# A change to a kernel

A Trainium2 kernel in raw Bass. Each change is traced through the code before it is run; then its result is given, and at the end why.

## The inputs

From the reference program:

~~~python
kernel_name = 'mk_flamingo_gated_d2_seqx_r4_02cdb5'
~~~

The reference program's inputs, by name, type and shape:

~~~text
x: float32 [16, 256, 256]
ctx_1024: float32 [16, 256, 256]
mask_B_ik0: int32 [16]
g_xattn: float32 [2]
g_ffn: float32 [2]
L0_xattn_Wq: float32 [256, 256]
L0_xattn_Wk: float32 [256, 256]
L0_xattn_Wv: float32 [256, 256]
L0_xattn_bv: float32 [256]
L0_xattn_Wo: float32 [256, 256]
L0_xattn_bo: float32 [256]
L0_ffn_gate_w: float32 [8, 256]
L0_ffn_up_w: float32 [8, 256, 256]
L0_ffn_up_b: float32 [8, 256]
L0_ffn_down_w: float32 [8, 256, 256]
L0_ffn_down_b: float32 [8, 256]
L0_ffn_sh_up_w: float32 [256, 256]
L0_ffn_sh_up_b: float32 [256]
L0_ffn_sh_down_w: float32 [256, 256]
L0_ffn_sh_down_b: float32 [256]
L1_xattn_W_q: float32 [256, 256]
L1_xattn_W_k: float32 [256, 256]
L1_xattn_W_v: float32 [256, 256]
L1_xattn_W_o: float32 [256, 256]
L1_ffn_Wp: float32 [256, 256]
L1_ffn_sim_matrix: float32 [8, 256]
L1_ffn_temperature: float32 []
L1_ffn_W1: float32 [8, 256, 1024]
L1_ffn_b1: float32 [8, 1024]
L1_ffn_W2: float32 [8, 1024, 256]
L1_ffn_b2: float32 [8, 256]
~~~

## The kernel

This version passes the check below. Parts that the changes do not touch are left out, as marked.

~~~python
from contextlib import ExitStack, nullcontext
import concourse.bass as bass
from concourse import mybir
P = 128
F32 = mybir.dt.float32
F32R = mybir.dt.float32r
BF16 = mybir.dt.bfloat16
I32 = mybir.dt.int32
U32 = mybir.dt.uint32
ALU = mybir.AluOpType
ACT = mybir.ActivationFunctionType
AX_X = mybir.AxisListType.X
# ... lines 13 to 15 left out
class Step:
    def __init__(self, pair, off, count):
        self.pair, self.off, self.count = pair, off, count
    def at(self, d):
        return self.pair * 2 + (self.off + d)
    def half(self, d):
        return self.pair + (self.off + d) // 2
    def par(self, d):
        return (self.off + d) % 2
    def has(self, d):
        return not isinstance(self.pair, int) or 0 <= self.at(d) < self.count
# ... lines 27 to 29 left out
def pipeline(eng, step, count, first, last, head, tail, while_below=None):
# ... lines 31 to 40 left out
def need(eng, sem, value, base=0):
    if isinstance(value, int) and value <= 0:
        return
    eng.wait_ge(sem, value + base)
# ... lines 45 to 49 left out
class Resident:
    def __init__(self, nc, ctx, tokens, width):
        def sb(name, shape, dt):
            return ctx.enter_context(nc.sbuf_tensor(name, shape, dt))
        self.x = sb("x_rows", [P, tokens // P, width], F32)
        self.ident = sb("ident", [P, P], F32)
# ... lines 56 to 59 left out
        self.tanh_gates = sb("tanh_gates", [P, 4], F32)
# ... lines 61 to 66 left out
def setup_phase(nc, keep, g_xattn, g_ffn):
    with ExitStack() as ctx:
# ... lines 69 to 73 left out
        def _(sp):
            for n, g in enumerate((g_xattn, g_ffn)):
                row = g.rearrange("(a n) -> a n", a=1)
                sp.dma_start(gates[:, 2 * n:2 * n + 2], row.to_broadcast((P, 2))).then_inc(gates_loaded, 16)
        @block.scalar
        def _(act):
            act.wait_ge(gates_loaded, 32)
            nc.scalar.activation(keep.tanh_gates[:], gates[:], ACT.Tanh)
        @block.gpsimd
        def _(pool):
            nc.gpsimd.memset(keep.ident[:], 0.0).then_inc(idents_cleared, 1)
            nc.gpsimd.memset(keep.ident16[:], 0.0).then_inc(idents_cleared, 1)
            pool.wait_ge(idents_cleared, 2)
            for ident in (keep.ident, keep.ident16):
                nc.gpsimd.affine_select(out=ident[:], in_=ident[:], compare_op=ALU.not_equal, fill=1.0,
                                        base=0, pattern=[[-1, P]], channel_multiplier=1)
    clear_semaphores(nc, [gates_loaded, idents_cleared])
TS = 256
# ... lines 92 to 104 left out
        def sb(name, shape, dt=F32):
            return ctx.enter_context(nc.sbuf_tensor(tag + name, shape, dt))
# ... lines 107 to 114 left out
class ExpertWeights:
    def __init__(self, nc, ctx, layer, D, F):
        tag = f"t{layer}_"
        def sb(name, shape, dt=F32):
            return ctx.enter_context(nc.sbuf_tensor(tag + name, shape, dt))
        def sem(name):
            s = ctx.enter_context(nc.semaphore(tag + name))
            self.all_sems.append(s)
            return s
# ... lines 124 to 132 left out
    def load_first(self, eng, up_w, down_w, down_b):
# ... lines 134 to 136 left out
        eng.dma_start(self.down_bias[:], row.to_broadcast((P,) + tuple(down_b.shape))).then_inc(self.bias_loaded, 16)
def layer_phase(nc, keep, routed, layer, x_in, ctx_in, lens, weights, biases, F, up_b, gate, shared, load_experts, xs, x_acc):
    B, S, D = ctx_in.shape
    H, HD = 16, D // 16
    KC, TC = D // P, S // P
    causal = soft = layer == 0
    scale = HD ** -0.5
    PAIRS = ((0, 0), (1, 0), (2, 0), (0, 1), (1, 1), (0, 2))
    STACK = HD * len(PAIRS)
    MASK_ROWS = 0 if causal else 2
    MAX_ROW = STACK + MASK_ROWS
    HH = H // 2
    VW = 2 * HD
    GH = P // VW
    GROUPS = H // GH
    NP = 2 * GH
    PAD = VW - HD
    gate_col = layer
# ... lines 155 to 164 left out
    with ExitStack() as ctx:
        def sb(name, shape, dt=F32):
            return ctx.enter_context(nc.sbuf_tensor(f"a{layer}_" + name, shape, dt))
# ... lines 168 to 171 left out
        def sem(name):
            s = ctx.enter_context(nc.semaphore(f"a{layer}_" + name))
            all_sems.append(s)
            return s
# ... lines 176 to 183 left out
        assert HH * HD == P
        ctx_rows = pair("ctx_rows", [P, TC, D])
# ... lines 186 to 194 left out
        qk = sb("qk", [P, 2 * KC, S])
# ... lines 196 to 199 left out
        v_pad = pair("v_pad", [P, PAD + TC * H * VW])
        ones_pad = sb("ones_pad", [P, PAD + HD + PAD])
        row_max = sb("row_max", [P, TC, H])
        max_rest = sb("max_rest", [P, TC, H])
        max_parts = sb("max_parts", [P, TC, 2, 3, HH], BF16)
        max_t = [pair(f"max_t{half}_", [3 * HH, S], BF16) for half in range(2)]
        probs = [sb(f"probs{n}", [P, 512]) for n in range(NP - 4)] + [w_rows[:, n].rearrange("p c d -> p (c d)") for n in range(4)]
        wo_rows = probs[0][:].rearrange("p (o m n half d) -> p o m n half d", o=KC, m=KC, n=GH, half=2)
        wo_t = sb("wo_t", [P, KC, D])
        den_recip = sb("den_recip", [P, KC, S])
        heads_t = pair("heads_t", [P, KC, S])
# ... lines 211 to 217 stand in the diff
            lens_f = sb("lens_f", [P, B])
            iota_t = sb("iota_t", [P, S])
            neg_col = sb("neg_col", [P, 1])
            valid = sb("valid", [P, S])
            mask_row = pair("mask_row", [P, S], BF16)
        rows = [rsb(f"rows{n}", [P, 2, TC, ROW]) for n in range(2)]
        r_stats = rsb("stats", [P, TC, 6])
        r_mean_var = rsb("mean_var", [P, TC, 2])
# ... lines 226 to 295 left out
        stage = [ctx.enter_context(nc.psum_tensor(f"a{layer}_stage{n}", [P, 512], F32)) for n in range(2)]
        scores = [ctx.enter_context(nc.psum_tensor(f"a{layer}_scores{n}", [P, 512], F32)) for n in range(2)]
        scores_t = [ctx.enter_context(nc.psum_tensor(f"a{layer}_scores_t{n}", [P, 512], F32)) for n in range(2)]
        pv = [ctx.enter_context(nc.psum_tensor(f"a{layer}_pv{n}", [P, 512], F32)) for n in range(2)]
        w_loaded = sem("w_loaded")
        w_turned = sem("w_turned")
        w_hi_done = sem("w_hi_done")
        w_ready = sem("w_ready")
        wo_ready = sem("wo_ready")
        consts_loaded = sem("consts_loaded")
        ones_filled = sem("ones_filled")
        consts_step = sem("consts_step")
# ... lines 308 to 313 stand in the diff
        mean_done = sem("mean_done")
        eps_added = sem("eps_added")
        rstd_done = sem("rstd_done")
        xn_ready = sem("xn_ready")
        x_biased = sem("x_biased")
        xn_turned = sem("xn_turned")
        ctx_turned = sem("ctx_turned")
        xn_hi_done = sem("xn_hi_done")
        ctx_hi_done = sem("ctx_hi_done")
# ... lines 323 to 325 left out
        k_done = sem("k_done")
        v_done = sem("v_done")
        q_ready = sem("q_ready")
        k_ready = sem("k_ready")
        v_ready = sem("v_ready")
# ... lines 331 to 347 left out
        pv_done = sem("pv_done")
# ... lines 349 to 389 left out
        x_stored = rsem("x_stored")
        if soft:
            sh_x_biased = rsem("sh_x_biased")
            sh_up_done = rsem("sh_up_done")
            sh_bent = rsem("sh_bent")
            sh_hidden_ready = rsem("sh_hidden_ready")
            sh_down_done = rsem("sh_down_done")
            sh_added = rsem("sh_added")
# ... lines 398 to 404 stand in the diff
        STACK_DMAS = 2 * len(PAIRS) + (0 if causal else 1)
        FIRST, LAST, HEAD, TAIL = -3, B + 1, 7, 8
        def w_view(w, n):
            return w[:, n].rearrange("p c (o d h) -> p (c o) d h", o=KC, d=HD) if n < 2 else w[:, n].rearrange("p c d -> p (c d)")
        def stage_view(n):
            return stage[n % 2][:].rearrange("p (c h d) -> p c d h", c=KC * KC, d=HD) if n < 2 else stage[n % 2][:]
        def x_rows(b):
            at = b * TC
            return keep.x[:, at:at + TC, :] if isinstance(b, int) else keep.x[:, bass.ds(at, TC), :]
        block = ctx.enter_context(nc.Block())
        @block.sync
        def _(sp):
            for n, w in enumerate(weights):
                sp.dma_start(w_rows[:, n], w.rearrange("(c p) d -> p c d", p=P)).then_inc(w_loaded, 16)
            for b in range(2):
                sp.dma_start(keep.x[:, TC * b:TC * b + TC, :], x_tiles[b]).then_inc(x_loaded[b], 16)
# ... lines 421 to 428 stand in the diff
            sp.dma_start(up_b_rows[:], up_b.rearrange("e (c p) -> (e c) p", p=P)).then_inc(r_loaded, 16)
            if soft:
                sh_up_w, sh_up_b, sh_down_w, sh_down_b = shared
                sp.dma_start(gate_rows[:], gate[0]).then_inc(r_loaded, 16)
                sp.dma_start(sh_up[:], sh_up_w.rearrange("(c p) f -> p c f", p=P)).then_inc(r_loaded, 16)
                sp.dma_start(sh_down[:], sh_down_w.rearrange("(c p) d -> p c d", p=P)).then_inc(r_loaded, 16)
                sp.dma_start(sh_up_b_rows[:], sh_up_b.rearrange("(c p) -> c p", p=P)).then_inc(r_loaded, 16)
                sp.dma_start(sh_down_bias[:], sh_down_b.rearrange("(a d) -> a d", a=1).to_broadcast((P, D))).then_inc(r_loaded, 16)
            else:
# ... lines 438 to 440 left out
                sp.dma_start(temp[:], temperature.rearrange("(a d) -> a d", a=1).to_broadcast((P, 1))).then_inc(r_loaded, 16)
# ... lines 442 to 446 left out
            def step(i):
                if i.has(5):
                    need(sp, stats_done, i.at(3) + 1)
                    sp.dma_start(x_rows(i.at(5)), x_tiles[i.at(5)]).then_inc(x_loaded[i.par(5)], 16)
                if i.has(4):
                    need(sp, ctx_turned, i.at(2) + 1)
                    sp.dma_start(ctx_rows[i.par(4)][:], ctx_tiles[i.at(4)]).then_inc(ctx_loaded[i.par(4)], 16)
                if i.has(2):
                    p = i.par(2)
                    need(sp, parts_ready, i.at(2) + 1)
                    for half in range(2):
# ... lines 458 to 460 left out
                        for q, k in PAIRS:
                            sp.dma_start(q_stack[p][at:at + HD, hs, :], parts[p][:, half, q, :]).then_inc(stacked[half][p], 16)
                            sp.dma_start(k_stack[p][at:at + HD, hs, :], parts[p][:, KC + half, k, :]).then_inc(stacked[half][p], 16)
                            at += HD
                        if not causal:
                            row = mask_row[p][STACK:STACK + 2, :].unsqueeze(1).to_broadcast((2, HH, S))
# ... lines 467 to 478 left out
        def _(pool):
# ... lines 480 to 484 left out
            if causal:
# ... lines 486 to 504 left out
            def rstd_of(b):
                pool.wait_ge(mean_done, b + 1)
                nc.gpsimd.tensor_tensor(var_eps[:], mean_var[:, :, 1], eps[:], ALU.add).then_inc(eps_added, 1)
                pool.wait_ge(eps_added, b + 1)
                nc.gpsimd.tensor_tensor(rstd[:], var_eps[:], minus_half[:], ALU.pow).then_inc(rstd_done, 1)
                if causal:
                    pool.wait_ge(xn_ready, b + 1)
                    if isinstance(b, int) and b == 0:
                        pool.wait_ge(bo_gated, 1)
                    nc.gpsimd.tensor_tensor(x_rows(b), x_rows(b), bo_rows[:].unsqueeze(1).to_broadcast((P, TC, D)), ALU.add).then_inc(x_biased, 1)
# ... lines 515 to 540 left out
            def route_rstd(i):
                b = i.at(-1)
                pool.wait_ge(r_mean_done, b + 1)
                nc.gpsimd.tensor_tensor(r_var_eps[:], r_mean_var[:, :, 1], eps[:], ALU.add).then_inc(r_eps_added, 1)
# ... lines 545 to 550 left out
            def bias_x(i):
# ... lines 552 to 555 left out
                nc.gpsimd.tensor_tensor(x_rows(b), x_rows(b), sh_down_bias[:].unsqueeze(1).to_broadcast((P, TC, D)), ALU.add).then_inc(sh_x_biased, 1)
            def send_rows(i):
                b, p = i.at(-2), i.par(-2)
# ... lines 559 to 564 left out
            def step(i):
                if i.has(2):
                    b, p = i.at(2), i.par(2)
                    pool.wait_ge(part_hi, b + 1)
                    nc.gpsimd.tensor_tensor(rest[:], qk[:], parts[p][:, :, 0, :], ALU.subtract).then_inc(part_rest, 1)
                if not soft and i.has(-2):
                    invert_norm(i)
                if i.has(2):
                    b, p = i.at(2), i.par(2)
# ... lines 574 to 584 left out
            for n in range(2):
                pool.wait_ge(rows_sent[n], 16 * 2 * TC * B // 2)
        @block.vector
        def _(dve):
            for n in range(2):
                nc.vector.memset(v_pad[n][:], 0.0).then_inc(consts_ready, 1)
                nc.vector.memset(k_stack[n][STACK:P, :, :], 1.0).then_inc(consts_ready, 1)
            for at, value in ((0, 0.0), (PAD, 1.0), (PAD + HD, 0.0)):
                nc.vector.memset(ones_pad[:, at:at + HD], value).then_inc(consts_ready, 1)
# ... lines 594 to 600 stand in the diff
            def ln_stats(b, n, x_par):
                dve.wait_ge(x_loaded[x_par], (n + 1) * 16)
                for c in range(TC):
                    last = nc.vector.bn_stats(stats[:, c, :], keep.x[:, b * TC + c, :])
                last.then_inc(stats_done, 1)
            def ln_mean(b):
                for c in range(TC):
                    last = nc.vector.bn_aggr(mean_var[:, c, :], stats[:, c, :])
                last.then_inc(mean_done, 1)
            def ln_apply(b, p):
                dve.wait_ge(rstd_done, b + 1)
                need(dve, xn_turned, b - 1)
                for c in range(TC):
                    last = nc.vector.tensor_scalar(xn[p][:, c, :], keep.x[:, b * TC + c, :], mean_var[:, c, 0:1],
                                                   rstd[:, c:c + 1], ALU.subtract, ALU.mult)
                last.then_inc(xn_ready, 1)
            dve.wait_ge(w_loaded, 64)
            for c in range(KC):
                for m in range(KC):
                    src = w_rows[:, 3, c, m * P:(m + 1) * P].rearrange("p (half n d) -> p half n d", half=2, d=HD)
                    for half in range(2):
                        last = nc.vector.tensor_copy(wo_rows[:, c, m, :, half, :], src[:, half])
            last.then_inc(wo_spread, 1)
            for n in range(3):
                dve.wait_ge(w_hi_done, n + 1)
                nc.vector.tensor_tensor(w_view(w_t[1], n), stage_view(n), w_view(w_t[0], n).bitcast(F32), ALU.subtract).then_inc(w_ready, 1)
            ln_stats(0, 0, 0)
# ... lines 628 to 633 stand in the diff
                nc.vector.tensor_scalar(sh_down[:], sh_down[:], 0.5, None, ALU.mult)
                nc.vector.tensor_scalar(sh_down_bias[:], sh_down_bias[:], keep.tanh_gates[:, ffn_gate_col:ffn_gate_col + 1], None,
                                        ALU.mult).then_inc(prep_done, 1)
            else:
                dve.wait_ge(sim_step, 3)
                nc.vector.tensor_scalar(sim_unit[:], sim_rows[:], sim_rnorm[:, 0:1], None, ALU.mult).then_inc(sim_step, 1)
                nc.vector.reciprocal(temp_recip[:], temp[:]).then_inc(prep_done, 1)
                dve.wait_ge(prep_done, 1)
# ... lines 642 to 651 stand in the diff
                        dve.wait_ge(stacked[1][p], i.half(2) * 16 * STACK_DMAS)
                    nc.vector.tensor_scalar(mask_row[p][STACK:STACK + 2, :], iota_t[STACK:STACK + 2, :], lens_f[STACK:STACK + 2, n],
                                            neg_col[STACK:STACK + 2, :], ALU.is_ge, ALU.mult).then_inc(valid_done, 1)
                    dve.wait_ge(valid_done, 2 * b + 2)
                    dve.wait_ge(k_done, b + 1)
                    nc.vector.tensor_tensor(qk[:, KC:2 * KC, :], stage[0][:].rearrange("p (c s) -> p c s", c=KC),
                                            valid[:].unsqueeze(1).to_broadcast((P, KC, S)), ALU.mult).then_inc(k_ready, 1)
            def invert_dens(i, d, m, part):
                b = i.at(d)
                cols = slice(part * P, part * P + P)
                dve.wait_ge(pv_done, b * GROUPS + (m + 1) * 2)
                nc.vector.reciprocal(den_recip[:, m, cols], pv[m][:, S + part * P:S + part * P + P]).then_inc(recip_done, 1)
            def divide(i, d, m):
                b, p = i.at(d), i.par(d)
                need(dve, o_done, b - 1)
                dve.wait_ge(recip_done, (b * KC + m + 1) * TC)
                nc.vector.tensor_tensor(heads_t[p][:, m, :], pv[m][:, 0:S], den_recip[:, m, :], ALU.mult).then_inc(heads_t_ready, 1)
            def update_x(i):
                b = i.at(-1)
                dve.wait_ge(o_done, b + 1)
                if causal:
                    dve.wait_ge(x_biased, b + 1)
                at = x_rows(b).rearrange("p c d -> p (c d)")
                nc.vector.scalar_tensor_tensor(out=at, in0=stage[1][:], scalar=keep.tanh_gates[:, gate_col:gate_col + 1],
                                               in1=at, op0=ALU.mult, op1=ALU.add).then_inc(x_updated, 1)
            def evac_v(i):
                b, p = i.at(1), i.par(1)
                dve.wait_ge(v_done, b + 1)
# ... lines 680 to 689 stand in the diff
                nc.vector.tensor_tensor(lo, bank[:], hi.bitcast(F32), ALU.subtract).then_inc(ready, 1)
            def row_maxima(i, h):
                dve.wait_ge(scores_done, i.at(1) * H + h + 1)
                bank = scores[h % 2]
                if causal:
                    nc.vector.reduce_max(row_max[:, 0, h:h + 1], bank[:, 0:P], AX_X)
                    nc.vector.reduce_max(row_max[:, 1, h:h + 1], bank[:, P:3 * P], AX_X).then_inc(maxed, 1)
                else:
                    nc.vector.reduce_max(row_max[:, :, h], bank[:].rearrange("p (c t) -> p c t", c=TC), AX_X).then_inc(maxed, 1)
            def split_max(i, half):
# ... lines 700 to 704 left out
                nc.vector.tensor_scalar(max_parts[:, :, half, 0, :], row_max[:, :, hs], -1.0, None, ALU.mult).then_inc(max_hi, 1)
                dve.wait_ge(max_hi, n)
                nc.vector.scalar_tensor_tensor(out=max_rest[:, :, hs], in0=row_max[:, :, hs], scalar=-1.0, in1=max_parts[:, :, half, 0, :],
                                               op0=ALU.mult, op1=ALU.subtract).then_inc(max_r1, 1)
# ... lines 709 to 724 left out
            def route_apply(i):
                b, p = i.at(-1), i.par(-1)
                dve.wait_ge(r_rstd_done, b + 1)
                need(dve, rows_sent[p], i.half(-1) * 16 * 2 * TC)
                for c in range(TC):
                    last = nc.vector.tensor_scalar(rows[p][:, 0, c, 0:D], keep.x[:, b * TC + c, :], r_mean_var[:, c, 0:1],
                                                   r_rstd[:, c:c + 1], ALU.subtract, ALU.mult)
# ... lines 732 to 735 left out
            def scale_scores(i):
                dve.wait_ge(gate_copied, i.at(-2) + 1)
                dve.wait_ge(rnorm_done, i.at(-2) + 1)
                for c in range(TC):
                    last = nc.vector.tensor_scalar(gate_scores[:, c, :], raw_scores[:, c, :], proj_rnorm[:, c:c + 1], temp_recip[:, 0:1], ALU.mult, ALU.mult)
# ... lines 741 to 746 left out
            def pick_index(i):
# ... lines 748 to 752 left out
                nc.vector.tensor_tensor(below_top[:], top[:], top[:, :, 0:1].to_broadcast((P, TC, E)), ALU.subtract).then_inc(below_done, 1)
# ... lines 754 to 756 left out
            def mark_chosen(i):
                b = i.at(-2)
                dve.wait_ge(index_f_done, b + 1)
                nc.vector.tensor_tensor(one_hot[:].rearrange("p k c e -> p (k c) e"),
                                        expert_iota[:].unsqueeze(1).to_broadcast((P, 2 * TC, E)),
                                        top_index_f[:].rearrange("p k c -> p (k c)").unsqueeze(2).to_broadcast((P, 2 * TC, E)),
                                        ALU.is_equal).then_inc(one_hot_done, 1)
                dve.wait_ge(one_hot_done, b + 1)
                nc.vector.tensor_tensor(chosen[:], one_hot[:, 0], one_hot[:, 1], ALU.add).then_inc(chosen_ready, 1)
            def sum_shares(i):
# ... lines 767 to 769 left out
                if soft:
# ... lines 771 to 774 left out
                    nc.vector.tensor_tensor(share[:], exps[:, :, 0:2], exp_recip[:].unsqueeze(2).to_broadcast((P, TC, 2)), ALU.mult).then_inc(share_step, 1)
                else:
                    nc.vector.tensor_tensor(share_sum[:], exps[:, :, 0], exps[:, :, 1], ALU.add).then_inc(share_step, 1)
            def weigh_rows(i):
                b, p = i.at(-2), i.par(-2)
                steps = b * SHARES
                if soft:
                    dve.wait_ge(share_step, steps + 3)
                    nc.vector.scalar_tensor_tensor(out=share_sum[:], in0=share[:, :, 0], scalar=1e-20, in1=share[:, :, 1],
                                                   op0=ALU.add, op1=ALU.add).then_inc(share_step, 1)
# ... lines 785 to 788 left out
                nc.vector.scalar_tensor_tensor(out=rows[p][:, :, :, D].rearrange("p k c -> p c k"), in0=halves[:, :, 0:2],
                                               scalar=keep.tanh_gates[:, ffn_gate_col:ffn_gate_col + 1],
                                               in1=share_recip[:].unsqueeze(2).to_broadcast((P, TC, 2)), op0=ALU.mult, op1=ALU.mult)
                nc.vector.tensor_copy(rows[p][:, :, :, D + 1], token_ids[:, bass.ds(b * TC, TC)].unsqueeze(1).to_broadcast((P, 2, TC))).then_inc(rows_ready, 1)
            def place_rows(i):
# ... lines 794 to 796 left out
                nc.vector.tensor_tensor(place[:], stage[1][:, 0:TC * E].rearrange("p (c e) -> p c e", c=TC),
                                        next_row[:].unsqueeze(1).to_broadcast((P, TC, E)), ALU.add).then_inc(placed, 1)
                dve.wait_ge(placed, b + 1)
                nc.vector.tensor_tensor(next_row[:], next_row[:], stage[1][:, TC * E:TC * E + E], ALU.add).then_inc(counted, 1)
                nc.vector.tensor_tensor(place_of[:].rearrange("p k c e -> p k (c e)"), one_hot[:].rearrange("p k c e -> p k (c e)"),
                                        place[:].rearrange("p c e -> p (c e)").unsqueeze(1).to_broadcast((P, 2, TC * E)), ALU.mult).then_inc(place_picked, 1)
            def sum_slots(i):
                b, p = i.at(-2), i.par(-2)
# ... lines 805 to 808 left out
            def bend_hidden(i):
                b = i.at(-2)
                dve.wait_ge(sh_bent, b + 1)
                flat = [t[:].rearrange("p c s -> p (c s)") for t in (sh_z, sh_tanh)]
                nc.vector.scalar_tensor_tensor(out=flat[0], in0=flat[1], scalar=1.0, in1=flat[0],
                                               op0=ALU.add, op1=ALU.mult).then_inc(sh_hidden_ready, 1)
            def add_shared(i):
                b = i.at(-2)
                dve.wait_ge(sh_down_done, b + 1)
                dve.wait_ge(sh_x_biased, b + 1)
                at = x_rows(b).rearrange("p c d -> p (c d)")
# ... lines 820 to 826 stand in the diff
                        dve.wait_ge(stats_done, i.at(4) + 1)
                    if i.has(1):
                        row_maxima(i, h)
                    if h == 0 and i.has(-1):
                        invert_dens(i, -1, 1, 0)
                    if h == 1 and i.has(-1):
                        invert_dens(i, -1, 1, 1)
                    if h == 2 and i.has(-1):
                        divide(i, -1, 1)
# ... lines 836 to 839 left out
                            scale_scores(i)
                        pick_top(i)
                    if h == 4 and i.has(-2):
                        pick_index(i)
                    if h == 5 and i.has(-2):
                        index_to_float(i)
                    if h == 5 and i.has(-1):
                        update_x(i)
                    if h == 6 and i.has(-2):
# ... lines 849 to 855 stand in the diff
                    if h == 8 and i.has(1):
                        split_max(i, 0)
                    if h == 9 and i.has(3):
                        turned_lo(i, xn_t, stage[0], xn_hi_done, xn_t_ready)
                    if h == 9 and i.has(-2):
                        place_rows(i)
                    if h == 10 and i.has(-2):
                        sum_shares(i)
                    if h == 10 and i.has(-1):
                        route_apply(i)
                    if h == 11 and i.has(4):
                        ln_stats(i.at(4), i.half(4), i.par(4))
# ... lines 868 to 879 left out
                    if h == 14 and i.has(4):
                        ln_apply(i.at(4), i.par(4))
# ... lines 882 to 895 left out
            tail_step(nc.vector.tensor_tensor(pad_slot_f[:], next_row[:].unsqueeze(2).to_broadcast((P, E, TT)),
                                              pad_offset[:].unsqueeze(1).to_broadcast((P, E, TT)), ALU.add))
            nc.vector.tensor_copy(pad_slot[:], pad_slot_f[:])
            tail_step(nc.vector.tensor_tensor(count[:], next_row[:], region_start[:], ALU.subtract))
            tail_step(nc.vector.tensor_tensor(beyond[:], count[:].unsqueeze(2).to_broadcast((P, E, J)),
                                              full_steps[:].unsqueeze(1).to_broadcast((P, E, J)), ALU.is_gt))
            tail_step(nc.vector.reduce_sum(n_tiles[:], beyond[:], AX_X))
            tail_step(nc.vector.tensor_copy(ends[:, 0:1], n_tiles[:, 0:1]))
            for e in range(1, E):
                tail_step(nc.vector.tensor_tensor(ends[:, e:e + 1], ends[:, e - 1:e], n_tiles[:, e:e + 1], ALU.add))
            nc.vector.tensor_copy(routed.used_tiles[:], ends[:, E - 1:E])
            tail_step(nc.vector.tensor_tensor(past[:], tile_iota[:].unsqueeze(2).to_broadcast((P, tiles, E)),
                                              ends[:].unsqueeze(1).to_broadcast((P, tiles, E)), ALU.is_ge))
            tail_step(nc.vector.reduce_sum(region[:], past[:], AX_X))
            tail_step(nc.vector.tensor_tensor(past_tiles[:], past[:], n_tiles[:].unsqueeze(1).to_broadcast((P, tiles, E)), ALU.mult))
            tail_step(nc.vector.reduce_sum(first_tile[:], past_tiles[:], AX_X))
            tail_step(nc.vector.tensor_tensor(in_region[:], tile_iota[:], first_tile[:], ALU.subtract))
            tail_step(nc.vector.tensor_scalar(row_f[:], region[:], float(R), None, ALU.mult))
            tail_step(nc.vector.scalar_tensor_tensor(out=row_f[:], in0=in_region[:], scalar=float(TS), in1=row_f[:], op0=ALU.mult, op1=ALU.add))
            nc.vector.tensor_copy(routed.tile_row[:], row_f[:])
            tail_step(nc.vector.tensor_tensor(group_f[:], past[:, :, E - 1], in_region[:], ALU.mult))
            tail_step(nc.vector.tensor_tensor(group_f[:], group_f[:], region[:], ALU.add))
            nc.vector.tensor_copy(routed.tile_group[:, 0:1], group_f[:, 0:1])
            nc.vector.tensor_copy(routed.tile_group[:, 1:1 + tiles], group_f[:])
            nc.vector.tensor_scalar(routed.tile_group[:, 1 + tiles:2 + tiles], group_f[:, tiles - 1:tiles], 1.0, None, ALU.add)
            tail_step(nc.vector.tensor_scalar(region[:], region[:], float(E - 1), None, ALU.min))
            nc.vector.tensor_copy(routed.tile_expert[:, 0:1], region[:, 0:1])
            nc.vector.tensor_copy(routed.tile_expert[:, 1:1 + tiles], region[:])
        @block.scalar
        def _(act):
            for n in range(3):
                act.wait_ge(w_turned, n + 1)
                nc.scalar.activation(w_view(w_t[0], n), stage_view(n), ACT.Copy).then_inc(w_hi_done, 1)
            act.wait_ge(w_turned, 4)
            nc.scalar.activation(wo_t[:].rearrange("p m d -> p (m d)"), stage[1][:], ACT.Copy).then_inc(wo_ready, 1)
# ... lines 931 to 936 stand in the diff
            if soft:
                nc.scalar.activation(gate_w[:], stage[1][:, 0:KC * E].rearrange("p (k e) -> p k e", k=KC), ACT.Copy).then_inc(prep_copied, 1)
                act.wait_ge(prep_turned, 3)
                nc.scalar.activation(sh_up_bias[:], stage[0][:, 0:KC], ACT.Copy)
                nc.scalar.activation(sh_half_bias[:], stage[0][:, 0:KC], ACT.Copy, scale=0.5).then_inc(prep_copied, 1)
                act.wait_ge(prep_copied, 3)
            else:
                nc.scalar.activation(gate_w[:, :, 0:D], stage[1][:].rearrange("p (k d) -> p k d", k=KC), ACT.Copy).then_inc(prep_copied, 1)
                act.wait_ge(prep_turned, 3)
                nc.scalar.activation(sim_t[:], stage[0][:, 0:KC * E].rearrange("p (k e) -> p k e", k=KC), ACT.Copy).then_inc(prep_copied, 1)
                act.wait_ge(prep_turned, 4)
                nc.scalar.activation(gate_w[:, :, D:D + E], stage[1][:, 0:KC * E].rearrange("p (k e) -> p k e", k=KC), ACT.Copy).then_inc(prep_copied, 1)
            def evac_q(i):
                b, p = i.at(2), i.par(2)
# ... lines 951 to 956 stand in the diff
                act.wait_ge(k_ready, b + 1)
                for half in range(2):
                    need(act, stacked[half][p], i.half(2) * 16 * STACK_DMAS)
                nc.scalar.activation(parts[p][:, :, 0, :], qk[:], ACT.Copy).then_inc(part_hi, 1)
            def cut_mid(i):
                act.wait_ge(part_rest, i.at(2) + 1)
                nc.scalar.activation(parts[i.par(2)][:, :, 1, :], rest[:], ACT.Copy).then_inc(part_mid, 1)
            def stack_max(i, d, half):
                b, p = i.at(d), i.par(d)
# ... lines 966 to 968 left out
                nc.scalar.activation(turned[:], stage[half][0:3 * HH, 0:S // 2].bitcast(BF16), ACT.Copy).then_inc(max_t_ready, 1)
# ... lines 970 to 973 left out
            def evac_xn(i):
                b, p = i.at(3), i.par(3)
                act.wait_ge(xn_turned, b + 1)
                need(act, q_done, b - 1)
                nc.scalar.activation(xn_t[p][0][:].rearrange("p c s -> p (c s)"), stage[0][:], ACT.Copy).then_inc(xn_hi_done, 1)
            def evac_ctx(i):
                b, p = i.at(3), i.par(3)
                act.wait_ge(ctx_turned, b + 1)
                need(act, v_done, b - 1)
                nc.scalar.activation(ctx_t[p][0][:].rearrange("p c s -> p (c s)"), stage[1][:], ACT.Copy).then_inc(ctx_hi_done, 1)
            def exponentials(i, h):
                b = i.at(0)
                width = 3 * P if causal else 4 * P
                act.wait_ge(scores_t_done, b * H + h + 1)
                if h % GH == 0:
                    need(act, pv_done, b * GROUPS + h // GH - 1)
                nc.scalar.activation(probs[h % NP][:, 0:width], scores_t[h % 2][:, 0:width], ACT.Exp).then_inc(probs_ready, 1)
            def evac_gate(i):
                b = i.at(-2)
                act.wait_ge(gate_done, b + 1)
                if soft:
                    need(act, index_done, b)
                    nc.scalar.activation(raw_scores[:], stage[1][:, 0:TC * E].rearrange("p (c e) -> p c e", c=TC), ACT.Copy).then_inc(gate_copied, 1)
                else:
# ... lines 998 to 1001 left out
                    for c in range(TC):
                        last = nc.scalar.activation(raw_scores[:, c, :], stage[c][:, D:D + E], ACT.Copy)
# ... lines 1004 to 1017 left out
            def evac_route(i):
                b = i.at(-1)
                act.wait_ge(r_xn_turned, b + 1)
                need(act, sh_up_done if soft else gate_done, b)
                nc.scalar.activation(r_xn_t[:].rearrange("p k s -> p (k s)"), stage[0][:], ACT.Copy).then_inc(r_xn_t_ready, 1)
            def copy_rows(i):
                b, p = i.at(-1), i.par(-1)
                act.wait_ge(r_xn_ready, b + 1)
                need(act, rows_sent[p], i.half(-1) * 16 * 2 * TC)
                nc.scalar.activation(rows[p][:, 1, :, 0:D], rows[p][:, 0, :, 0:D], ACT.Copy).then_inc(rows_copied, 1)
            def step(i):
                if i.has(2):
# ... lines 1030 to 1038 stand in the diff
                        evac_gate(i)
                    if h == 3 and soft and i.has(-2):
                        bend_up(i)
                    if h == 5 and i.has(2):
                        cut_mid(i)
                    if h == 6 and i.has(-2):
                        route_exps(i)
                    if h == 8 and i.has(3):
                        evac_xn(i)
# ... lines 1048 to 1057 left out
        def _(pe):
            pe.wait_ge(w_loaded, 64)
            for n in range(3):
                need(pe, w_ready, n - 1)
                for kc in range(KC):
                    for oc in range(KC):
                        last = nc.tensor.transpose(stage[n % 2][:, kc * D + oc * P:kc * D + oc * P + P],
                                                   w_rows[:, n, oc, kc * P:kc * P + P], keep.ident[:])
                last.then_inc(w_turned, 1)
            pe.wait_ge(wo_spread, 1)
            pe.wait_ge(w_ready, 2)
            for m in range(KC):
                for oc in range(KC):
                    last = nc.tensor.transpose(stage[1][:, m * D + oc * P:m * D + oc * P + P],
                                               wo_rows[:, oc, m].rearrange("p n half d -> p (n half d)"), keep.ident[:])
            last.then_inc(w_turned, 1)
# ... lines 1074 to 1079 stand in the diff
                for kc in range(KC):
                    last = nc.tensor.transpose(stage[1][:, kc * E:(kc + 1) * E], gate_rows[:, kc * P:(kc + 1) * P], keep.ident[0:E, 0:E])
                last.then_inc(prep_turned, 1)
# ... lines 1083 to 1088 stand in the diff
                        last = nc.tensor.transpose(stage[1][:, kc * D + oc * P:kc * D + oc * P + P], wp_rows[:, oc, kc * P:kc * P + P], keep.ident[:])
                last.then_inc(prep_turned, 1)
                pe.wait_ge(prep_copied, 1)
                pe.wait_ge(sim_step, 4)
                for kc in range(KC):
                    last = nc.tensor.transpose(stage[0][:, kc * E:(kc + 1) * E], sim_unit[:, kc * P:(kc + 1) * P], keep.ident[0:E, 0:E])
                last.then_inc(prep_turned, 1)
                pe.wait_ge(prep_copied, 3)
                for kc in range(KC):
# ... lines 1098 to 1104 left out
            def turn(bank, src, done):
                for kc in range(KC):
                    for c in range(TC):
                        last = nc.tensor.transpose(bank[:, kc * S + c * P:kc * S + c * P + P], src(c, kc), keep.ident[:])
# ... lines 1109 to 1130 left out
            def project_q(i):
                b, p = i.at(2), i.par(2)
# ... lines 1133 to 1136 left out
            def turn_max_late(i):
# ... lines 1138 to 1142 left out
                need(pe, v_ready, i.upto(0))
                need(pe, x_updated, i.at(-1))
                turn_max(i, 0, 1)
            def project_k(i):
                b, p = i.at(2), i.par(2)
                pe.wait_ge(ctx_t_ready, b + 1)
                pe.wait_ge(q_ready, b + 1)
                project_t(stage[0], 1, ctx_t[p], k_done)
            def gate_rows_of(i):
# ... lines 1152 to 1156 left out
                else:
                    need(pe, counted, b)
                    need(pe, k_ready, i.upto(2))
# ... lines 1160 to 1164 left out
            def shared_up(i):
                need(pe, k_ready, i.upto(2))
# ... lines 1167 to 1171 left out
            def project_heads(i):
# ... lines 1173 to 1175 left out
                for c in range(TC):
                    for m in range(KC):
                        last = nc.tensor.matmul(stage[1][:, c * D:(c + 1) * D], heads_t[i.par(-1)][:, m, c * P:(c + 1) * P], wo_t[:, m, :],
                                                start=(m == 0), stop=(m == KC - 1))
                last.then_inc(o_done, 1)
            def project_v(i):
# ... lines 1182 to 1184 left out
                project(stage[1], 2, ctx_t[i.par(1)], v_done)
            def rank(i):
                b = i.at(-2)
                need(pe, v_ready, i.upto(1))
# ... lines 1189 to 1198 left out
            def turn_xn(i):
                b, p = i.at(3), i.par(3)
                pe.wait_ge(xn_ready, b + 1)
                need(pe, k_ready, i.upto(2))
                need(pe, sh_bent if soft else gate_copied, i.upto(-2))
                turn(stage[0], lambda c, kc: xn[p][:, c, kc * P:kc * P + P], xn_turned)
            def turn_ctx(i):
                p = i.par(3)
                pe.wait_ge(ctx_loaded[p], (i.half(3) + 1) * 16)
                need(pe, counted, i.upto(-2))
                need(pe, v_ready, i.upto(1))
                need(pe, x_updated, i.at(0))
                turn(stage[1], lambda c, kc: ctx_rows[p][:, c, kc * P:kc * P + P], ctx_turned)
# ... lines 1212 to 1214 left out
            def turn_route(i):
                b, p = i.at(-1), i.par(-1)
# ... lines 1217 to 1230 left out
            def score_head(i, h):
                b, p = i.at(1), i.par(1)
# ... lines 1233 to 1237 left out
                if causal:
# ... lines 1239 to 1247 left out
            def score_head_t(i, h):
                b, p = i.at(0), i.par(0)
# ... lines 1250 to 1254 left out
                if causal:
# ... lines 1256 to 1264 left out
            def mix_group(i, g):
                b, p = i.at(0), i.par(0)
                pe.wait_ge(probs_ready, b * H + (g + 1) * GH)
                if g == 0:
                    pe.wait_ge(v_ready, b + 1)
# ... lines 1270 to 1272 left out
                own = PAD * (1 - half)
                for what in range(2):
                    for t in range(TC):
                        first, col = (t * P, t * S) if causal else (0, t * S)
                        for n in range(GH):
                            h = g * GH + n
                            at = own + (t * H + h) * VW
                            cols = v_pad[p][:, at:at + VW] if what == 0 else ones_pad[:, own:own + VW]
                            last = nc.tensor.matmul(bank[n * VW:(n + 1) * VW, what * S + first:what * S + S], cols,
                                                    probs[h % NP][:, col:col + S - first], start=(half == 0 and what == 0 and t == 0),
                                                    stop=(half == 1 and what == 1 and t == TC - 1), tile_position=(0, n * VW))
                last.then_inc(pv_done, 1)
            def step(i):
# ... lines 1286 to 1291 left out
                for h in range(H):
                    if i.has(1):
                        score_head(i, h)
                    if i.has(0):
                        score_head_t(i, h)
                        if h % GH == 1 and h > GH:
                            mix_group(i, h // GH - 1)
# ... lines 1299 to 1318 left out
                if i.has(0):
                    mix_group(i, GROUPS - 1)
            pipeline(pe, step, B, FIRST, LAST, HEAD, TAIL)
    clear_semaphores(nc, all_sems)
def expert_phase(nc, keep, routed, held, layer, F, act_func, up_w, down_w, down_b, xs, x_acc):
    D = keep.x.shape[2]
    tokens = keep.x.shape[1] * P
    E = EXPERTS
    KC, FC = D // P, F // P
# ... lines 1328 to 1333 left out
    with ExitStack() as ctx:
        def sb(name, shape, dt=F32):
            return ctx.enter_context(nc.sbuf_tensor(tag + name, shape, dt))
        def sem(name):
            s = ctx.enter_context(nc.semaphore(tag + name))
            all_sems.append(s)
            return s
# ... lines 1341 to 1407 left out
        def _(sp):
# ... lines 1409 to 1420 left out
            def step(i):
# ... lines 1422 to 1427 left out
                if i.has(2):
                    sp.wait_ge(meta_ready, t + 1)
                    sp.wait_ge(xs_turned, t + 1)
                    load_rows(i.at(2), i.par(0))
# ... lines 1432 to 1434 left out
        def _(pool):
# ... lines 1436 to 1441 left out
            def step(i):
                t, p = i.at(0), i.par(0)
# ... lines 1444 to 1449 left out
                for c in range(TT):
                    pool.indirect_dma_start(out=x_acc, out_offset=bass.IndirectOffsetOnAxis(ap=token[p][:, c:c + 1], axis=0),
                                            in_=y[p][:, c, :], in_offset=None, compute_op=ALU.add).then_inc(y_sent[p], 16)
# ... lines 1453 to 1460 left out
        def _(dve):
            def turn_out(t, n):
                dve.wait_ge(xs_turned, t + 1)
                src = turned[:, 0:KC * TS]
                if split:
                    hi, lo = (parts[n][:].rearrange("p k s -> p (k s)") for parts in (xs_hi, xs_lo))
                    nc.vector.tensor_copy(hi, src).then_inc(xs_hi_done, 1)
                    dve.wait_ge(xs_hi_done, t + 1)
                    nc.vector.tensor_tensor(lo, src, hi.bitcast(F32), ALU.subtract).then_inc(xs_t_ready, 1)
                else:
                    nc.vector.tensor_copy(xs_t[n][:].rearrange("p k s -> p (k s)"), src).then_inc(xs_t_ready, 1)
# ... lines 1472 to 1483 left out
            def step(i):
                t, p = i.at(0), i.par(0)
# ... lines 1486 to 1492 left out
                if i.has(1):
                    turn_out(i.at(1), i.par(1))
                dve.wait_ge(y_done, t + 1)
                nc.vector.tensor_tensor(y_biased[p][:], y_bank[:].rearrange("p (c d) -> p c d", c=TT),
                                        down_bias[:, bass.ds(e, 1), :].to_broadcast((P, TT, D)), ALU.add).then_inc(bias_added, 1)
                dve.wait_ge(bias_added, t + 1)
                dve.wait_ge(meta_ready, t + 1)
                for c in range(TT):
                    last = nc.vector.tensor_scalar(y[p][:, c, :], y_biased[p][:, c, :], weight[p][:, c:c + 1], None, ALU.mult)
# ... lines 1502 to 1507 left out
        def _(act):
            def round_hidden(t, g):
# ... lines 1510 to 1512 left out
                nc.scalar.activation(hidden_hi[:, g * PER_BANK:(g + 1) * PER_BANK, :].rearrange("p k s -> p (k s)"),
                                     h_bank[g][:], ACT.Copy).then_inc(hidden_hi_done, 1)
# ... lines 1515 to 1529 left out
        def _(pe):
            def turn(t, n, half):
                pe.wait_ge(xs_loaded[n], 16 * (half + 1))
                for kc in range(KC):
                    for c in range(TT):
                        last = nc.tensor.transpose(turned[:, kc * TS + c * P:kc * TS + c * P + P], xs_rows[n][:, c, kc * P:(kc + 1) * P], keep.ident[:])
                last.then_inc(xs_turned, 1)
            turn(0, 0, 0)
            def step(i):
                t, p = i.at(0), i.par(0)
                e = expert_of(pe, t)
                def through(n):
# ... lines 1542 to 1557 left out
                    if i.has(1):
                        turn(i.at(1), i.par(1), i.half(1))
# ... lines 1560 to 1578 left out
def gated_flamingo(nc, p, out):
    x, ctx_in, lens = p["x"], p["ctx_1024"], p["mask_B_ik0"]
    B, S, D = x.shape
# ... lines 1582 to 1587 left out
        keep = Resident(nc, ctx, tokens, D)
# ... lines 1589 to 1606 left out
INPUTS = (["x", "ctx_1024", "mask_B_ik0", "g_xattn", "g_ffn"]
          + [f"L0_xattn_{n}" for n in ("Wq", "Wk", "Wv", "bv", "Wo", "bo")]
# ... lines 1609 to 1611 left out
def kernel(**inputs):
# ... lines 1613 to 1622 left out
    B, S, D = inputs["x"].shape
# ... lines 1624 to 1627 left out
~~~

## The check

Each version is built for the chip and then run in the instruction-level simulator with its race detector on. The run must end, and the outputs must be finite and agree with the reference within bounds. A version can fail by a data race, a semaphore race, a deadlock, NaN or inf, wrong values, a read of memory that it has not written, or a refusal by the build. The simulator fills memory that was never written with NaN and refuses most reads of bytes that still belong to an earlier tile. The race detector takes semaphore waits and drains, with what follows from them, as order. Queue order serves between TensorE's matmuls and transposes, except in the row-tile case below; on another engine it does not order a compute instruction's write after an earlier compute instruction's read, whatever the distance. It also counts as data races, when nothing orders them, two engines on one PSUM bank and 32-partition quadrant, reads included; two matmuls from different row tiles of one tiling mode into one bank and quadrant; and two Pool instructions in which different Q7 cores both read or both write the same 16 partitions, the cores being counted from each operand's start partition. A wait on an engine's compute instruction covers its earlier compute instructions. Most reads of SBUF or PSUM bytes last written under another tensor's name are refused, padding included.

## Change 1, to the kernel above

~~~diff
--- before.py
+++ after.py
@@ -211,7 +211,8 @@
         if causal:
             mask_st = sb("mask_st", [P, 2, P], BF16)
             mask_ts = sb("mask_ts", [P, 2, P], BF16)
-            bv_rows = sb("bv_rows", [P, TC, D])
+            bv_rows = sb("bv_rows", [P, KC, GH, 2, HD])
+            bv_cols = sb("bv_cols", [P, KC, P])
             bo_rows = sb("bo_rows", [P, D])
         else:
             lens_i = sb("lens_i", [P, B], I32)
@@ -308,6 +309,11 @@
         consts_ready = sem("consts_ready")
         bo_gated = sem("bo_gated")
         wo_spread = sem("wo_spread")
+        bv_spread = sem("bv_spread")
+        bv_turned = sem("bv_turned")
+        bv_copied = sem("bv_copied")
+        bv_mixed = sem("bv_mixed")
+        bo_summed = sem("bo_summed")
         x_loaded = sems("x_loaded")
         ctx_loaded = sems("ctx_loaded")
         stats_done = sem("stats_done")
@@ -398,7 +404,7 @@
         x_tiles = x_in.rearrange("b (c p) d -> b p c d", p=P)
         ctx_tiles = ctx_in.rearrange("b (c p) d -> b p c d", p=P)
         acc_tiles = x_acc[0:tokens, :].rearrange("(b c p) d -> b p c d", c=TC, p=P)
-        N_CONSTS = 3 if causal else 1
+        N_CONSTS = 2 if causal else 1
         N_READY = 8
         N_LOADS = 6 if soft else 4
         SHARES = 5 if soft else 2
@@ -421,8 +427,7 @@
             sp.dma_start(ctx_rows[0][:], ctx_tiles[0]).then_inc(ctx_loaded[0], 16)
             if causal:
                 bv, bo = biases
-                for c in range(TC):
-                    sp.dma_start(bv_rows[:, c], bv.rearrange("(a d) -> a d", a=1).to_broadcast((P, D))).then_inc(consts_loaded, 16)
+                sp.dma_start(ctx_rows[1][:, 0], bv.rearrange("(a d) -> a d", a=1).to_broadcast((P, D))).then_inc(consts_loaded, 16)
                 sp.dma_start(bo_rows[:], bo.rearrange("(a d) -> a d", a=1).to_broadcast((P, D))).then_inc(consts_loaded, 16)
             else:
                 sp.dma_start(lens_i[:], lens.rearrange("(a n) -> a n", a=1).to_broadcast((P, B))).then_inc(consts_loaded, 16)
@@ -594,7 +599,11 @@
             dve.wait_ge(consts_ready, N_READY)
             dve.wait_ge(consts_loaded, 16 * N_CONSTS)
             if causal:
-                nc.vector.tensor_scalar(bo_rows[:], bo_rows[:], keep.tanh_gates[:, gate_col:gate_col + 1], None, ALU.mult).then_inc(bo_gated, 1)
+                for m in range(KC):
+                    src = ctx_rows[1][:, 0, m * P:(m + 1) * P].rearrange("p (half n d) -> p half n d", half=2, d=HD)
+                    for half in range(2):
+                        last = nc.vector.tensor_copy(bv_rows[:, m, :, half, :], src[:, half])
+                last.then_inc(bv_spread, 1)
             else:
                 nc.vector.tensor_copy(lens_f[:], lens_i[:]).then_inc(bo_gated, 1)
                 dve.wait_ge(bo_gated, 1)
@@ -628,6 +637,11 @@
             dve.wait_ge(stats_done, 1)
             ln_mean(0)
             ln_apply(0, 0)
+            if causal:
+                dve.wait_ge(bv_mixed, 1)
+                nc.vector.tensor_tensor(bo_rows[:], bo_rows[:], stage[1][:, D:2 * D], ALU.add).then_inc(bo_summed, 1)
+                dve.wait_ge(bo_summed, 1)
+                nc.vector.tensor_scalar(bo_rows[:], bo_rows[:], keep.tanh_gates[:, gate_col:gate_col + 1], None, ALU.mult).then_inc(bo_gated, 1)
             dve.wait_ge(r_consts_ready, 1)
             dve.wait_ge(r_loaded, 16 * N_LOADS)
             if soft:
@@ -642,10 +656,7 @@
             def evac_k(i):
                 b, p = i.at(2), i.par(2)
                 need(dve, part_rest, b)
-                if causal:
-                    dve.wait_ge(k_done, b + 1)
-                    nc.vector.tensor_copy(qk[:, KC:2 * KC, :].rearrange("p c s -> p (c s)"), stage[0][:]).then_inc(k_ready, 1)
-                else:
+                if not causal:
                     n = bass.ds(b, 1)
                     nc.vector.tensor_scalar(valid[:], iota_t[:], lens_f[:, n], None, ALU.is_lt).then_inc(valid_done, 1)
                     if i.has(0):
@@ -680,10 +691,7 @@
                 need(dve, pv_done, (b - 1) * GROUPS)
                 out = v_pad[p][:, PAD:].rearrange("p (n w) -> p n w", w=VW)[:, :, 0:HD]
                 src = stage[1][:].rearrange("p (n w) -> p n w", w=HD)
-                if causal:
-                    nc.vector.tensor_tensor(out, src, bv_rows[:].rearrange("p c (h w) -> p (c h) w", w=HD), ALU.add).then_inc(v_ready, 1)
-                else:
-                    nc.vector.tensor_copy(out, src).then_inc(v_ready, 1)
+                nc.vector.tensor_copy(out, src).then_inc(v_ready, 1)
             def turned_lo(i, out, bank, hi_done, ready):
                 hi, lo = (x[:].rearrange("p c s -> p (c s)") for x in out[i.par(3)])
                 dve.wait_ge(hi_done, i.at(3) + 1)
@@ -820,7 +828,7 @@
                 nc.vector.scalar_tensor_tensor(out=at, in0=stage[1][:], scalar=keep.tanh_gates[:, ffn_gate_col:ffn_gate_col + 1],
                                                in1=at, op0=ALU.mult, op1=ALU.add).then_inc(sh_added, 1)
             def step(i):
-                if i.has(2):
+                if not causal and i.has(2):
                     evac_k(i)
                 for h in range(H):
                     if h == 12 and i.has(4):
@@ -849,7 +857,7 @@
                         mark_chosen(i)
                     if h == 6 and i.has(-1):
                         route_stats(i)
-                    if h == 7 and i.has(1):
+                    if h == 7 and not causal and i.has(1):
                         evac_v(i)
                     if h == 7 and i.has(-1):
                         route_mean(i)
@@ -931,6 +939,9 @@
             if not soft:
                 act.wait_ge(r_loaded, 16 * N_LOADS)
                 nc.scalar.activation(sim_sq[:], sim_rows[:], ACT.Square, accum_out=sim_ss[:, 0:1]).then_inc(sim_step, 1)
+            if causal:
+                act.wait_ge(bv_turned, 1)
+                nc.scalar.activation(bv_cols[:].rearrange("p m c -> p (m c)"), stage[0][:, 0:KC * P], ACT.Copy).then_inc(bv_copied, 1)
             act.wait_ge(prep_turned, 1)
             nc.scalar.activation(routed.up_bias[:], stage[0][:, 0:E * FC], ACT.Copy).then_inc(prep_copied, 1)
             act.wait_ge(prep_turned, 2)
@@ -951,6 +962,16 @@
                 act.wait_ge(q_done, b + 1)
                 need(act, part_rest, b)
                 nc.scalar.activation(qk[:, 0:KC, :].rearrange("p c s -> p (c s)"), stage[0][:], ACT.Copy, scale=scale).then_inc(q_ready, 1)
+            def evac_k(i):
+                b = i.at(2)
+                act.wait_ge(k_done, b + 1)
+                nc.scalar.activation(qk[:, KC:2 * KC, :].rearrange("p c s -> p (c s)"), stage[0][:], ACT.Copy).then_inc(k_ready, 1)
+            def evac_v(i):
+                b, p = i.at(1), i.par(1)
+                act.wait_ge(v_done, b + 1)
+                need(act, pv_done, (b - 1) * GROUPS)
+                nc.scalar.activation(v_pad[p][:, PAD:].rearrange("p (n w) -> p n w", w=VW)[:, :, 0:HD],
+                                     stage[1][:].rearrange("p (n w) -> p n w", w=HD), ACT.Copy).then_inc(v_ready, 1)
             def cut_hi(i):
                 b, p = i.at(2), i.par(2)
                 act.wait_ge(q_ready, b + 1)
@@ -1030,9 +1051,13 @@
                     evac_q(i)
                 if i.has(0):
                     stack_max(i, 0, 1)
+                if causal and i.has(2):
+                    evac_k(i)
                 for h in range(H):
                     if i.has(0):
                         exponentials(i, h)
+                    if h == 7 and causal and i.has(1):
+                        evac_v(i)
                     if h == 1 and i.has(2):
                         cut_hi(i)
                     if h == 1 and i.has(-2):
@@ -1074,6 +1099,12 @@
             pe.wait_ge(w_ready, 3)
             pe.wait_ge(wo_ready, 1)
             pe.wait_ge(consts_ready, N_READY)
+            if causal:
+                pe.wait_ge(bv_spread, 1)
+                for m in range(KC):
+                    last = nc.tensor.transpose(stage[0][:, m * P:(m + 1) * P], bv_rows[:, m].rearrange("p n half d -> p (n half d)"), keep.ident[:])
+                last.then_inc(bv_turned, 1)
+                pe.wait_ge(bv_copied, 1)
             pe.wait_ge(r_loaded, 16 * N_LOADS)
             nc.tensor.transpose(stage[0][:, 0:E * FC], up_b_rows[:], keep.ident[0:E * FC, 0:E * FC]).then_inc(prep_turned, 1)
             if soft:
@@ -1083,6 +1114,10 @@
                 pe.wait_ge(prep_copied, 1)
                 nc.tensor.transpose(stage[0][:, 0:KC], sh_up_b_rows[:], keep.ident[0:KC, 0:KC]).then_inc(prep_turned, 1)
                 pe.wait_ge(prep_copied, 3)
+                for m in range(KC):
+                    last = nc.tensor.matmul(stage[1][:, D:2 * D], bv_cols[:, m, :], wo_t[:, m, :], start=(m == 0), stop=(m == KC - 1))
+                last.then_inc(bv_mixed, 1)
+                pe.wait_ge(bo_gated, 1)
             else:
                 for kc in range(KC):
                     for oc in range(KC):
~~~

### Trace

1. Hunks in order.
 - `bv_rows` becomes [P, KC, GH, 2, HD]; `bv_cols` [P, KC, P] is new.
 - Five semaphores are added: `bv_spread`, `bv_turned`, `bv_copied`, `bv_mixed`, `bo_summed`.
 - `N_CONSTS` goes from 3 to 2 when causal.
 - Sync loads `bv` once, into `ctx_rows[1][:, 0]`.
 - DVE permutes it into `bv_rows` in place of gating `bo_rows`.
 - After `ln_apply(0, 0)`, DVE adds `stage[1][:, D:2 * D]` to `bo_rows` and gates the sum.
 - The causal branches of `evac_k` and `evac_v` leave DVE, definitions and calls.
 - ACT gains a `bv_cols` copy from `stage[0]`, plus `evac_k` and `evac_v` with their calls.
 - PE gains two `bv` transposes into `stage[0]`, two matmuls into `stage[1]`, and waits on `bv_copied` and `bo_gated`.

2. Shapes. `assert HH * HD == P` with H = 16 gives HD = 16, D = 256, KC = 2. `stage[0]` viewed as (c s) with c = KC gives S = 256, TC = 2. VW = 32, GH = 4. `bv_rows` holds 2·4·2·16 = 256 floats, as before. `bv_cols` adds 256 floats, 1 KiB per partition. That growth is small, and the total cannot be formed from the printed lines.

3. Constant loads. Causal issues two DMAs of 16 on `consts_loaded`, and DVE waits for 16·2 = 32, the full total. Both `ctx_rows[1][:, 0]` and `bo_rows` have landed before DVE reads either.

4. Does the real context tile overwrite the staged `bv` too early? Sync at step -3 has `i.has(4)` with at(4) = 1, par 1, so its target is `ctx_rows[1]`. Its wait is `need(sp, ctx_turned, i.at(2) + 1)` = 0, which returns with no wait. That guard does nothing here.
 Earlier in the same step, however, `i.has(5)` with at(5) = 2 runs `need(sp, stats_done, i.at(3) + 1)`, a wait for 1. `stats_done` reaches 1 at `ln_stats(0, 0, 0)`, which follows the four `bv` copies in DVE's program. A wait on that instruction covers the earlier copies, and those follow the wait of 32. Both the write-after-read and the write-after-write are ordered, given more than two batches, as HEAD = 7 peeled steps suggest. This closes on `need(sp, stats_done, i.at(3) + 1)`.

5. The permutation. For m = 0, source columns 0..127 split as (half 2, n 4, d 16), and `src[:, half]` [P, 4, 16] goes to `bv_rows[:, m, :, half, :]`. m = 0, 1 and half = 0, 1 fill every element. The same split builds `wo_rows`, so row order in `bv_cols[:, m, :]` matches `wo_t[:, m, :]`. Each transpose of 128 equal rows yields 128 equal columns. The matmul therefore gives bv·Wo in every output row, [128, 256].

6. Algebra. Each softmax row sums to one after `den_recip`, so adding bv to V equals adding bv·Wo to the output. Then tanh(g)·(bo + bv·Wo) is added by Pool and tanh(g)·heads·Wo by `update_x`. The values agree up to fp32 rounding.

7. PSUM at setup. Before the transposes, PE has waited `w_ready` 3 and `wo_ready` 1, so `stage[0]` and `stage[1]` are read out. ACT waits `bv_turned`, reads columns 0..255 that were just written, and increments `bv_copied`. PE waits that before the `up_b_rows` transpose into `stage[0]`.
 For `stage[1]`, ACT's `gate_w` copy raises `prep_copied` to 2, and PE waits for 3 before the matmuls. DVE waits `bv_mixed` to read the bank, and PE waits `bo_gated` before leaving the block. No two engines meet on either bank. The first matmul has start and the second accumulates, with no other group open there. DVE has one PSUM input, which the Trainium skill's PSUM page allows.

8. Does the setup form a cycle? DVE emits `bv_spread` before its waits on `w_hi_done`. PE needs `bv_spread`, ACT needs `bv_turned`, PE needs `bv_copied`, then `r_loaded` and `prep_copied` 3, which ACT supplies without DVE. DVE reaches `bv_mixed` after `ln_apply(0, 0)`, whose `rstd_done` Pool supplies before its own `pool.wait_ge(bo_gated, 1)`. Pool's next needs, `xn_ready` and `bo_gated`, come from DVE without any wait on Pool in between; `r_consts_ready` is awaited only after. Sync issues `r_loaded` before its steps. No cycle appears. `soft` and `causal` are the same flag, so the matmuls inside PE's `if soft` meet their partners. In layer 1 the new semaphores are untouched.

9. `bo_rows`. The in-place add is followed by a wait on `bo_summed` before the in-place multiply, which answers the vector page's warning about same-engine reads after writes. Pool reads after `bo_gated`.

10. `evac_k` on ACT dropped `need(dve, part_rest, b)`. Can it overwrite K in `qk` while Pool subtracts batch b-1, or while ACT's own `cut_hi` reads? `evac_q`, earlier in the same ACT step under the same `i.has(2)`, runs `need(act, part_rest, b)`. Pool's b-th `part_rest` followed `part_hi` b, so it also covers `cut_hi(b-1)`. For b = 0 there is no earlier reader. Closed by that wait. `cut_hi` waits `k_ready`, and Pool's read follows `part_hi`.

11. `evac_k` blocking. ACT now waits `k_done` before exponentials. `project_k` needs `q_ready` b+1, raised by `evac_q` just before, and `ctx_t_ready` from the previous step. `stack_max` between them needs PE's late turn, whose printed needs, `v_ready` upto(0) and `x_updated`, belong to earlier steps. PE's order there is left out, but neither piece waits on `k_ready`.

12. `evac_v` on ACT. At b = 2 it waits `pv_done` 4, so the mixes of batch 0 on `v_pad[0]` are done; at b = 0 and 1 nothing is needed. The DVE memsets of `v_pad` precede because PE waited `consts_ready` before producing `v_done`. The view is [P, 32, 16] on both sides.

13. Can ACT hang at `evac_v`? By then it has issued exponentials 0..7, so `mix_group` for groups 0 and 1 can proceed. The call site of `project_v` is left out. DVE formerly stopped after `row_maxima` 7 for the same `v_done`, which limited `score_head` in the same way. ACT's `evac_gate` at h == 1 and its exponentials 0..6 precede this wait, so DVE's work through h = 6 is not held back.

14. Did PE rely on DVE order for reuse of the banks? Printed reuse waits name the semaphore: `turn_xn` and `shared_up` wait `k_ready`; `rank`, `turn_ctx` and the late maximum turn wait `v_ready`. Waits of `turn_route` and the soft gate are left out. The late turn each step already puts the previous V evacuation before that step's heads.

15. Weighing. No fault is found in the printed lines. The riskiest access is the context DMA over `ctx_rows[1]`, closed by the `stats_done` wait of step -3. Remaining doubt lies in hidden bank waits, the hidden `project_v` position and the extra 1 KiB. The forecast is a pass.

Verdict before the run: it passes the check (chance of passing: 81 in 100).

### Result

The version passed the check.

## Why change 1 passed

A near version failed with a data race:

~~~text
PsumBankConflict: PSUM bank conflict (core 0): PE WRITE(a0_stage1) and the earlier Activation READ(a0_stage1) both use PSUM bank 1, partitions 0-31, and nothing orders them: the earlier instruction is Activation instruction #8 and engine PE is only synchronized with Activation instructions through #7.
Prior Instruction I-3244 : ACT Activation wait:S[r0_prep_turned]>=2 out=[dt.float32@r0_gate_w_set:[[16, 128], [1, 16]]] in=[dt.float32@a0_stage1_set:[[512, 128], [1, 16]], 0, 1, 0] func=ActivationFunctionType.Copy  update:S[r0_prep_copied]++1
[cut]
~~~

From that version to this one:

~~~diff
--- before.py
+++ after.py
@@ -1114,8 +1114,8 @@
                 pe.wait_ge(prep_copied, 1)
                 nc.tensor.transpose(stage[0][:, 0:KC], sh_up_b_rows[:], keep.ident[0:KC, 0:KC]).then_inc(prep_turned, 1)
+                pe.wait_ge(prep_copied, 3)
                 for m in range(KC):
                     last = nc.tensor.matmul(stage[1][:, D:2 * D], bv_cols[:, m, :], wo_t[:, m, :], start=(m == 0), stop=(m == KC - 1))
                 last.then_inc(bv_mixed, 1)
-                pe.wait_ge(prep_copied, 3)
                 pe.wait_ge(bo_gated, 1)
             else:
~~~

The added `bv_mixed` matmuls write `stage[1][:, D:2 * D]`, in the bank that ACT still reads for `gate_w` through `stage[1][:, 0:KC * E]`. The columns are disjoint, but the check counts two engines on one PSUM bank and 32-partition quadrant as a race, and the Trainium skill's PSUM page says that a TensorE write beside a ScalarE read at disjoint columns of one bank × quadrant collides.

In the passing version `pe.wait_ge(prep_copied, 3)` stands before the matmul loop. `prep_copied` reaches 1 at `routed.up_bias`, 2 at the `gate_w` copy and 3 at the `sh_half_bias` copy, so the read of `stage[1]` is finished before PE writes.

The near version moves that wait below the matmuls. PE has then met only `pe.wait_ge(prep_copied, 1)`. The message fits: I-3244, the copy into `r0_gate_w` that waits `S[r0_prep_turned]>=2`, is Activation instruction #8, and PE is synchronized only through #7. From the printed ACT code, #7 is the `up_bias` copy, counting the tanh and counting `bv_cols` as #6. The write in question is a PE write to `a0_stage1`; its instruction is cut, and it is likely the first `bv_mixed` matmul.

The other end is held by `dve.wait_ge(bv_mixed, 1)` and `pe.wait_ge(bo_gated, 1)`.

The trace in hindsight. The forecast was right. Step 7 decided it: it names the `gate_w` read and "PE waits for 3 before the matmuls", the wait that the near version has only after them.

Step 2 is false in "`bv_rows` holds 2·4·2·16 = 256 floats, as before": the old [P, TC, D] held 2·256 = 512. With `bv_cols` at 256 the net growth is 0, so step 15's "extra 1 KiB" is false too.

Steps 11, 13 and 14 rested partly on left-out PE lines, and step 4's "HEAD = 7 peeled steps suggest" on a guess. The pass settles their doubts, and the doubt over space, for this check; it says nothing of a chip.

To carry over. When a setup matmul is added into a PSUM bank that another engine is still evacuating, check that the wait before it counts far enough to cover that evacuation, even where the columns are disjoint.
